# Rebalancing of the last feed-forward pipeline between the scalar and vector engines, and of pair work between batch steps in the weight-folding phase

A Trainium2 kernel in raw Bass, reviewed for correctness before it was run.

## The reference

~~~python
import numpy as np
import jax
import jax.numpy as jnp
def _softmax(x, axis=-1):
    return jax.nn.softmax(x, axis=axis)
def _gelu(x):
    return jax.nn.gelu(x, approximate=True)
def _silu(x):
    return jax.nn.silu(x)
def _sigmoid(x):
    return jax.nn.sigmoid(x)
def _layernorm(x, axis=-1, eps=1e-05):
    m = jnp.mean(x, axis=axis, keepdims=True)
    v = jnp.var(x, axis=axis, keepdims=True)
    return (x - m) / jnp.sqrt(v + eps)
def _scatter_add(tgt, idx, src, axis=0):
    return tgt.at[idx].add(src)
def _segment_sum(src, seg, n):
    return jax.ops.segment_sum(src, seg, n)
kernel_name = 'mk_xattn_ffn_d2_seqx_r8_519b75'
def setup_inputs(seed: int=0):
    np.random.seed(seed)
    _w = jnp.asarray
    def _rec_inputs():
        import jax
        import jax.numpy as jnp
        _rk = jax.random.key(seed)
        x = 0.5 + 0.2887 * jax.random.normal(jax.random.fold_in(_rk, 1), (4, 256, 256), jnp.float32)
        _lenS = 256 - jax.random.randint(jax.random.fold_in(_rk, 7), (4,), 0, max(1, 256 // 4) + 1, jnp.int32)
        _lenS2 = 256 - jax.random.randint(jax.random.fold_in(_rk, 8), (4,), 0, max(1, 256 // 4) + 1, jnp.int32)
        _ctx_512P = jax.random.normal(jax.random.fold_in(_rk, 11), (4, 16, 64), jnp.float32)
        _ctx_512c = jax.random.dirichlet(jax.random.fold_in(_rk, 511), 0.3 * jnp.ones((16,), jnp.float32), (4, 256))
        _ctx_512t = jnp.einsum('bsk,bkd->bsd', _ctx_512c, _ctx_512P)
        _ctx_512t = _ctx_512t * jax.lax.rsqrt(jnp.mean(jnp.square(_ctx_512t)) + 1e-12) * 0.953939
        ctx_512 = -0.000392918 + 0.999932 * (_ctx_512t + 0.3 * jax.random.normal(jax.random.fold_in(_rk, 611), (4, 256, 64), jnp.float32))
        return (x, ctx_512)
    x, ctx_512 = _rec_inputs()
    def _L0_xattn_setup():
        import jax, jax.numpy as jnp
        import numpy as np
        B, N, D = (16, 256, 64)
        H = 4
        TOP_K_RATIO = 0.3
        key = jax.random.key(seed)
        k1, k2, k3, k4 = jax.random.split(key, 4)
        h = jax.random.normal(k1, (B, N, D), dtype=jnp.float32)
        adj_raw = jax.random.uniform(k2, (B, N, N), dtype=jnp.float32)
        lim = 1.0 / np.sqrt(D)
        Wq = jax.random.uniform(k3, (D, D), minval=-lim, maxval=lim, dtype=jnp.float32)
        Wk = jax.random.uniform(k4, (D, D), minval=-lim, maxval=lim, dtype=jnp.float32)
        gamma_raw = jnp.float32(-0.85)
        return {'h': h, 'adj_raw': adj_raw, 'Wq': Wq, 'Wk': Wk, 'gamma_raw': gamma_raw}
    _L0_xattn_all = _L0_xattn_setup()
    _L0_xattn_in = {k: v for k, v in _L0_xattn_all.items() if k in ('Wq', 'Wk', 'gamma_raw')}
    del _L0_xattn_all
    def _L0_ffn_setup():
        import jax, jax.numpy as jnp
        import numpy as np
        H, I, E = (256, 512, 8)
        B, S = (2, 256)
        key = jax.random.key(seed)
        ks = jax.random.split(key, 5)
        scale = 0.02
        return {'hidden_states': jax.random.normal(ks[0], (B, S, H), dtype=jnp.float32), 'router_w': jax.random.normal(ks[1], (H, E), dtype=jnp.float32) * scale, 'gate_w': jax.random.normal(ks[2], (E, H, I), dtype=jnp.float32) * scale, 'up_w': jax.random.normal(ks[3], (E, H, I), dtype=jnp.float32) * scale, 'down_w': jax.random.normal(ks[4], (E, I, H), dtype=jnp.float32) * scale}
    _L0_ffn_all = _L0_ffn_setup()
    _L0_ffn_in = {k: v for k, v in _L0_ffn_all.items() if k in ('router_w', 'gate_w', 'up_w', 'down_w')}
    del _L0_ffn_all
    def _L1_xattn_setup():
        import jax, jax.numpy as jnp
        import numpy as np
        B, S, L = (2, 128, 128)
        DIM_Q, H, K, D_C, D_CQ, R = (256, 16, 128, 64, 192, 64)
        def _rope_tables(length, dim):
            inv = 1.0 / 10000.0 ** (jnp.arange(0, dim, 2, dtype=jnp.float32) / dim)
            f = jnp.arange(length, dtype=jnp.float32)[:, None] * inv[None, :]
            sin = jnp.repeat(jnp.sin(f), 2, axis=-1)
            cos = jnp.repeat(jnp.cos(f), 2, axis=-1)
            return (sin, cos)
        def _rotate_half(x):
            half = x.shape[-1] // 2
            return jnp.concatenate([-x[..., half:], x[..., :half]], axis=-1)
        def _apply_rope(x, sin, cos):
            return x * cos + _rotate_half(x) * sin
        key = jax.random.key(seed)
        ks = jax.random.split(key, 8)
        return {'hidden_q': jax.random.normal(ks[0], (B, S, DIM_Q), jnp.float32), 'kv_c': jax.random.normal(ks[1], (B, L, D_C), jnp.float32), 'Wq': jax.random.normal(ks[2], (H * K, DIM_Q), jnp.float32) / np.sqrt(DIM_Q).astype(np.float32), 'w_kc_q': jax.random.normal(ks[3], (H, K, D_CQ), jnp.float32) / np.sqrt(K).astype(np.float32), 'w_kc_kv': jax.random.normal(ks[4], (H, K, D_C), jnp.float32) / np.sqrt(K).astype(np.float32), 'W_qr': jax.random.normal(ks[5], (H, D_CQ, R), jnp.float32) / np.float32(np.sqrt(D_CQ) * np.sqrt(R)), 'W_kr': jax.random.normal(ks[6], (H, D_C, R), jnp.float32) / np.sqrt(D_C).astype(np.float32), 'Wo': jax.random.normal(ks[7], (DIM_Q, H * K), jnp.float32) / np.sqrt(H * K).astype(np.float32)}
    _L1_xattn_all = _L1_xattn_setup()
    _L1_xattn_in = {k: v for k, v in _L1_xattn_all.items() if k in ('Wq', 'w_kc_q', 'w_kc_kv', 'W_qr', 'W_kr', 'Wo')}
    del _L1_xattn_all
    def _L1_ffn_setup():
        import jax, jax.numpy as jnp
        import numpy as np
        EPS = 1e-05
        def _quant_weight(w):
            scale = jnp.mean(jnp.abs(w)) + EPS
            wq = jnp.clip(jnp.round(w / scale), -1.0, 1.0)
            return (wq, scale)
        def _quant_act(x):
            s = jnp.max(jnp.abs(x), axis=-1, keepdims=True) / 127.0 + EPS
            xq = jnp.clip(jnp.round(x / s), -128.0, 127.0)
            return (xq, s)
        def _qlinear(x, w):
            wq, ws = _quant_weight(w)
            xq, xs = _quant_act(x)
            y = jnp.einsum('bsi,oi->bso', xq, wq)
            return y * xs * ws
        key = jax.random.key(seed)
        k1, k2, k3, k4 = jax.random.split(key, 4)
        H, I = (256, 1024)
        x = jax.random.normal(k1, (4, 512, H), dtype=jnp.float32)
        w_gate = jax.random.normal(k2, (I, H), dtype=jnp.float32) * (1.0 / np.sqrt(H))
        w_up = jax.random.normal(k3, (I, H), dtype=jnp.float32) * (1.0 / np.sqrt(H))
        w_down = jax.random.normal(k4, (H, I), dtype=jnp.float32) * (1.0 / np.sqrt(I))
        return {'x': x, 'w_gate': w_gate, 'w_up': w_up, 'w_down': w_down}
    _L1_ffn_all = _L1_ffn_setup()
    _L1_ffn_in = {k: v for k, v in _L1_ffn_all.items() if k in ('w_gate', 'w_up', 'w_down')}
    del _L1_ffn_all
    return {'x': x, 'ctx_512': ctx_512, 'L0_xattn_Wq': _L0_xattn_in['Wq'], 'L0_xattn_Wk': _L0_xattn_in['Wk'], 'L0_xattn_gamma_raw': _L0_xattn_in['gamma_raw'], 'L0_ffn_router_w': _L0_ffn_in['router_w'], 'L0_ffn_gate_w': _L0_ffn_in['gate_w'], 'L0_ffn_up_w': _L0_ffn_in['up_w'], 'L0_ffn_down_w': _L0_ffn_in['down_w'], 'L1_xattn_Wq': _L1_xattn_in['Wq'], 'L1_xattn_w_kc_q': _L1_xattn_in['w_kc_q'], 'L1_xattn_w_kc_kv': _L1_xattn_in['w_kc_kv'], 'L1_xattn_W_qr': _L1_xattn_in['W_qr'], 'L1_xattn_W_kr': _L1_xattn_in['W_kr'], 'L1_xattn_Wo': _L1_xattn_in['Wo'], 'L1_ffn_w_gate': _L1_ffn_in['w_gate'], 'L1_ffn_w_up': _L1_ffn_in['w_up'], 'L1_ffn_w_down': _L1_ffn_in['w_down']}
def reference(x, ctx_512, L0_xattn_Wq, L0_xattn_Wk, L0_xattn_gamma_raw, L0_ffn_router_w, L0_ffn_gate_w, L0_ffn_up_w, L0_ffn_down_w, L1_xattn_Wq, L1_xattn_w_kc_q, L1_xattn_w_kc_kv, L1_xattn_W_qr, L1_xattn_W_kr, L1_xattn_Wo, L1_ffn_w_gate, L1_ffn_w_up, L1_ffn_w_down):
    import jax
    import jax.numpy as jnp
    def _L0_xattn_ref(h, adj_raw, Wq, Wk, gamma_raw):
        import jax, jax.numpy as jnp
        import numpy as np
        B, N, D = (16, 256, 64)
        H = 4
        TOP_K_RATIO = 0.3
        b, n, dm = h.shape
        d = dm // H
        Q = (h @ Wq.T).reshape(b, n, H, d).transpose(0, 2, 1, 3)
        K = (h @ Wk.T).reshape(b, n, H, d).transpose(0, 2, 1, 3)
        sim = jnp.einsum('bhnd,bhmd->bnm', Q, K) / (jnp.sqrt(jnp.float32(d)) * H)
        k = max(1, int(n * TOP_K_RATIO))
        topk_vals = jax.lax.top_k(sim, k)[0]
        threshold = topk_vals[:, :, -1:]
        sparse_mask = (sim >= threshold).astype(sim.dtype)
        A_learned = jax.nn.sigmoid(sim) * sparse_mask
        A_learned = (A_learned + jnp.swapaxes(A_learned, -1, -2)) * 0.5
        gamma = jax.nn.sigmoid(gamma_raw)
        return (1.0 - gamma) * adj_raw + gamma * A_learned
    def _L0_ffn_ref(hidden_states, router_w, gate_w, up_w, down_w):
        import jax, jax.numpy as jnp
        import numpy as np
        H, I, E = (256, 512, 8)
        B, S = (2, 256)
        hidden_shape = hidden_states.shape
        x = hidden_states.reshape(-1, hidden_shape[-1])
        route = jax.nn.sigmoid(x @ router_w)
        max_ind = jnp.argmax(route, axis=1)
        max_prob = jnp.take_along_axis(route, max_ind[:, None], axis=1)
        out = jnp.zeros_like(x)
        num_experts = gate_w.shape[0]
        for e in range(num_experts):
            mask = (max_ind == e)[:, None]
            h = jax.nn.silu(x @ gate_w[e]) * (x @ up_w[e])
            out = out + jnp.where(mask, h @ down_w[e], 0.0)
        out = out * max_prob
        return out.reshape(hidden_shape)
    def _L1_xattn_ref(hidden_q, kv_c, Wq, w_kc_q, w_kc_kv, W_qr, W_kr, Wo):
        import jax, jax.numpy as jnp
        import numpy as np
        B, S, L = (2, 128, 128)
        DIM_Q, H, K, D_C, D_CQ, R = (256, 16, 128, 64, 192, 64)
        def _rope_tables(length, dim):
            inv = 1.0 / 10000.0 ** (jnp.arange(0, dim, 2, dtype=jnp.float32) / dim)
            f = jnp.arange(length, dtype=jnp.float32)[:, None] * inv[None, :]
            sin = jnp.repeat(jnp.sin(f), 2, axis=-1)
            cos = jnp.repeat(jnp.cos(f), 2, axis=-1)
            return (sin, cos)
        def _rotate_half(x):
            half = x.shape[-1] // 2
            return jnp.concatenate([-x[..., half:], x[..., :half]], axis=-1)
        def _apply_rope(x, sin, cos):
            return x * cos + _rotate_half(x) * sin
        Bv, Sv, _ = hidden_q.shape
        _, Lv, _ = kv_c.shape
        q_hk = (hidden_q @ Wq.T).reshape(Bv, Sv, H, K)
        q_big = jnp.einsum('bshk,hkq->bshq', q_hk, w_kc_q)
        sin_q, cos_q = _rope_tables(Sv, D_CQ)
        q_big = _apply_rope(q_big, sin_q[None, :, None, :], cos_q[None, :, None, :])
        sin_k, cos_k = _rope_tables(Lv, D_C)
        kv_r = _apply_rope(kv_c, sin_k[None], cos_k[None])
        q_r = jnp.einsum('bshq,hqr->bhsr', q_big, W_qr)
        k_r = jnp.einsum('bld,hdr->bhlr', kv_r, W_kr)
        scores = jnp.einsum('bhsr,bhlr->bhsl', q_r, k_r)
        attn = jax.nn.softmax(scores, axis=-1)
        ctx_c = jnp.einsum('bhsl,bld->bhsd', attn, kv_r)
        ctx_lat = jnp.einsum('bhsd,hkd->bhsk', ctx_c, w_kc_kv)
        ctx = ctx_lat.transpose(0, 2, 1, 3).reshape(Bv, Sv, H * K)
        return ctx @ Wo.T
    def _L1_ffn_ref(x, w_gate, w_up, w_down):
        import jax, jax.numpy as jnp
        import numpy as np
        EPS = 1e-05
        def _quant_weight(w):
            scale = jnp.mean(jnp.abs(w)) + EPS
            wq = jnp.clip(jnp.round(w / scale), -1.0, 1.0)
            return (wq, scale)
        def _quant_act(x):
            s = jnp.max(jnp.abs(x), axis=-1, keepdims=True) / 127.0 + EPS
            xq = jnp.clip(jnp.round(x / s), -128.0, 127.0)
            return (xq, s)
        def _qlinear(x, w):
            wq, ws = _quant_weight(w)
            xq, xs = _quant_act(x)
            y = jnp.einsum('bsi,oi->bso', xq, wq)
            return y * xs * ws
        gate = jax.nn.silu(_qlinear(x, w_gate))
        up = _qlinear(x, w_up)
        return _qlinear(gate * up, w_down)
    x = x + _L0_xattn_ref(ctx_512, _layernorm(x, axis=-1), L0_xattn_Wq, L0_xattn_Wk, L0_xattn_gamma_raw)
    x = x + _L0_ffn_ref(_layernorm(x, axis=-1), L0_ffn_router_w, L0_ffn_gate_w, L0_ffn_up_w, L0_ffn_down_w)
    x = x + _L1_xattn_ref(_layernorm(x, axis=-1), ctx_512, L1_xattn_Wq, L1_xattn_w_kc_q, L1_xattn_w_kc_kv, L1_xattn_W_qr, L1_xattn_W_kr, L1_xattn_Wo)
    x = x + _L1_ffn_ref(_layernorm(x, axis=-1), L1_ffn_w_gate, L1_ffn_w_up, L1_ffn_w_down)
    return x
_drawn_inputs = setup_inputs
def setup_inputs(seed=0):
    import zlib
    import numpy as np
    out = dict(_drawn_inputs(seed))
    spreads = {}
    factors = {'L0_ffn_router_w': 4.373,
     'L0_ffn_gate_w': 4.073,
     'L0_ffn_up_w': 4.043,
     'L0_ffn_down_w': 4.047}
    for name, (base, spread) in spreads.items():
        noise = np.random.default_rng([zlib.crc32(name.encode()), seed]).standard_normal(out[name].shape)
        drawn = base * np.exp(spread * noise) if base else spread * noise
        out[name] = jnp.asarray(drawn.astype(out[name].dtype))
    for name, factor in factors.items():
        out[name] = (out[name] * factor).astype(out[name].dtype)
    return out
~~~

## The kernel before

This version passed the check below.

Parts that the change does not touch are left out, as marked.

~~~python
from contextlib import ExitStack
import concourse.bass as bass
from concourse import mybir
from concourse.alu_op_type import AluOpType as ALU
F32 = mybir.dt.float32
BF16 = mybir.dt.bfloat16
U32 = mybir.dt.uint32
I32 = mybir.dt.int32
ACT = mybir.ActivationFunctionType
AX = mybir.AxisListType.X
P = 128
B, N, D = 4, 256, 256
T = B * N // P
HALVES = N // P
C = D // P
DC = 64
TOPK = max(1, int(N * 0.3))
ROUNDS = -(-TOPK // 8)
E, I = 8, 512
SLOTS = T + E - 1
HEADS, HK, QD, R = 16, 128, 192, 64
PAIRS = HEADS // 2
QH = QD // 2
FI = 1024
MAGIC = 1.5 * 2.0 ** 23
LN_EPS = 1e-5
Q_EPS = 1e-5
LOWEST = -3.0e38
HEADS_OF = (range(0, 6), range(6, 11), range(11, HEADS), ())
PAIRS_OF = ((), (0, 1, 2), (3, 4, 5), (6, 7))
def program(nc, x, ctx, w0q, w0k, gamma, router, gate_w, up_w, down_w, w1q, kcq, kckv, wqr, wkr, wo,
            fg, fu, fd, rope_q, rope_k, out, moe_in, moe_out):
    es = ExitStack()
    with es:
        def sb(name, shape, dt=F32):
            return es.enter_context(nc.sbuf_tensor(name, shape, dt))
        def sem(name):
            return es.enter_context(nc.semaphore(name))
        big = sb("big", [P, 3 * 8192])
        gate_sb = big[:, 0:8192].rearrange("p (e c i) -> p e c i", e=E, c=C)
        up_sb = big[:, 8192:16384].rearrange("p (e c i) -> p e c i", e=E, c=C)
        down_sb = big[:, 16384:24576].rearrange("p (e c i) -> p e c i", e=E, c=I // P)
        w1q_sb = big[:, 0:4096].rearrange("p (h m) -> p h m", h=HEADS)
        kcq_sb = big[:, 4096:7168].rearrange("p (h q) -> p h q", h=HEADS)
        wo_sb = big[:, 8192:12288].rearrange("p (c n) -> p c n", c=C)
        kckv_sb = big[:, 12288:13312].rearrange("p (h d) -> p h d", h=HEADS)
        woT_sb = big[:, 13312:14336].rearrange("p (b h m) -> p b h m", b=2, h=2)
        sim = big[:, 16384:18432].rearrange("p (t m) -> p t m", t=T)
        sig = big[:, 18432:20480].rearrange("p (t m) -> p t m", t=T)
        adj = big[:, 20480:22528].rearrange("p (t m) -> p t m", t=T)
        left = big[:, 22528:23040].rearrange("p (b m) -> p b m", b=2)
        asum = big[:, 23040:23552].rearrange("p (b m) -> p b m", b=2)
        ctx_sb = big[:, 23552:24064].rearrange("p (t d) -> p t d", t=T)
        rT = big[:, 24064:24576].rearrange("p (c n) -> p c n", c=C)
        ctxT_all = big[:, 0:8192].rearrange("p (a n) -> p a n", a=PAIRS)
        cosq = big[:, 8192:8960]
        sinq = big[:, 8960:9728]
        m1 = big[:, 16384:17920].rearrange("p (b j n) -> p b j n", b=2, j=3)
        m2 = big[:, 17920:19456].rearrange("p (b j n) -> p b j n", b=2, j=3)
        roped = big[:, 19456:20992].rearrange("p (b j n) -> p b j n", b=2, j=3)
        probsT = big[:, 20992:22016].rearrange("p (k g n) -> p k g n", k=2, g=4)
        qrT = big[:, 22016:22528].rearrange("p (b n) -> p b n", b=2)
        yg = big[:, 0:2048].rearrange("p (t m) -> p t m", t=T)
        kr_all = sb("kr_all", [P, PAIRS, T * P])
        a_all = sb("a_all", [P, PAIRS, C, 2 * QD])
        m_all = sb("m_all", [P, PAIRS, D])
        x_sb = sb("x_sb", [P, T, D])
        ln_sb = sb("ln_sb", [P, T, D])
        lnT = sb("lnT", [P, C, T * P])
        bufA = sb("bufA", [P, T * P])
        bufB = sb("bufB", [P, T * P])
        ctxT = bufA[0:DC, :]
        kvrT = bufB[0:DC, :]
        uT = lnT[0:DC, 0, :]
        wkr_sb = lnT[0:DC, 1, :]
        kvr = sb("kvr", [P, T, DC])
        krope = sb("krope", [P, 2, HALVES, DC])
        ktmp = ln_sb[:, 0:2, :].rearrange("p a m -> p (a m)").rearrange("p (t d) -> p t d", t=T)
        w0q_sb = sb("w0q_sb", [DC, DC])
        w0k_sb = sb("w0k_sb", [DC, DC])
        g_sb = sb("g_sb", [DC, DC])
        router_sb = sb("router_sb", [P, C, E])
        ident = sb("ident", [P, P])
        identb = sb("identb", [P, P], BF16)
        tri = sb("tri", [P, P], BF16)
        ones = sb("ones", [P, P])
        onesb = sb("onesb", [P, P], BF16)
        zero = sb("zero", [P, D])
        m8 = sb("m8", [P, 2, 8])
        spare = sb("spare", [P, 1])
        stats = sb("stats", [P, T, 6])
        mv = sb("mv", [P, T, 2])
        rstd = sb("rstd", [P, T])
        veps = sb("veps", [P, T])
        neghalf = sb("neghalf", [P, T])
        gam = sb("gam", [P, 4])
        route = sb("route", [P, T, E])
        top = sb("top", [P, T])
        first = sb("first", [P, T])
        eq = sb("eq", [P, T, E])
        onehot = sb("onehot", [P, T, E], BF16)
        eminus = sb("eminus", [P, E])
        kslot = sb("kslot", [P, 8])
        slotno = sb("slotno", [P, SLOTS])
        below = sb("below", [P, E, E])
        cmp = sb("cmp", [P, SLOTS * E])
        nslots = sb("nslots", [P, E])
        offs = sb("offs", [P, E])
        ends = sb("ends", [P, E])
        place = sb("place", [P, T, E])
        posf = sb("posf", [P, T])
        pos = sb("pos", [P, T], U32)
        slot_f = sb("slot_f", [P, SLOTS])
        slot_e = sb("slot_e", [P, SLOTS], I32)
        xs = ln_sb[:, 0:3, :]
        silu_g = ln_sb[:, 3:7, :].rearrange("p (b c) m -> p b (c m)", b=2)
        xsT = lnT[:, 0, 0:512].rearrange("p (b m) -> p b m", b=2)
        hid = lnT[:, 1, :].rearrange("p (b m) -> p b m", b=2)
        hidT = bufA[:, :].rearrange("p (b m) -> p b m", b=2)
        ys = bufB[:, 0:512].rearrange("p (b m) -> p b m", b=2)
# ... lines 121 to 129 left out
        FCHUNKS = B * (PAIRS - 2)
        FW = 3 * FI * D // P // FCHUNKS
# ... lines 132 to 141 left out
        qgub = big[:, 11264:11776].bitcast(BF16)
        qguT = big[:, 22528:23552].bitcast(BF16).rearrange("p (b n) -> p b n", b=2)
        fsum = sb("fsum", [P, 3])
        fscale = sb("fscale", [P, 3])
# ... lines 146 to 151 left out
        psum = es.enter_context(nc.psum_tensor("psum", [P, 8, 512], F32))
        ps = [psum[:, i, :] for i in range(8)]
        psb = [ps[i].bitcast(BF16) for i in range(8)]
        names = """x_in0 x_in1 ctx_in w0_in gam_in router_in rope_k_in wkr_in w1q_in kcq_in wo_in kckv_in
            gate_in up_in down_in zero_out ident_ok masks_ok kvr_ok  ctxT_ps ctxT_ok g_ps g_ok uT_ps uT_ok
# ... lines 157 to 164 left out
            fw_in0 fw_in1 fw_in2 fsum_ok ftot_ps fscale_ok fround_ok fclip_ok fq_ok fT_ps fT_ok fT_ok2 stat3_ok gu_ok rstd3_ok
            s_ok  qb_ok qbT_ps qbT_ok g2_ps u2_ps silu2_ok s2_ok  qb2_ok qb2T_ps qb2T_ok
            yd_ps x4_ok""".split()
        S = {n: sem(n) for n in names}
        def link(eng, name, count, ins):
# ... lines 170 to 172 left out
        CTXT_BANK, UT_BANK = (0, 1, 3, 4), (2, 0, 1, 3)
# ... lines 174 to 350 left out
        def _(act):
# ... lines 352 to 385 left out
            for b in range(B):
                for h in HEADS_OF[b]:
# ... lines 388 to 392 left out
                    else:
                        rest = P - QH
                        act.copy(tiles[:, :, :, QH:P], w[:, :, :, 0:rest])
                        act.copy(a_all[:, h // 2, :, 2 * P:3 * P].rearrange("p c (f q) -> p c f q", f=2), w[:, :, :, rest:QH])\
                           .then_inc(S["a_ok"], 1)
                for a in PAIRS_OF[b]:
                    for i in range(2):
                        act.wait_ge(S["kr_ps"], 2 * a + i + 1)
# ... lines 401 to 428 left out
                    act.wait_ge(S[f"ys_out{n2}"], landed)
                act.copy(ys[:, n2, :], ps[6][:, 0:D]).then_inc(S["ys_ok"], 1)
            act.wait_ge(S["scat_out"], 16 * T)
            def step(s, n2, landed):
                silu(s, n2, past(s, 2))
                if past(s, 1):
                    hidden_T(s - 1, 1 - n2, past(s, 3))
                if not (isinstance(s, int) and s == SLOTS - 1):
                    tokens_T(s + 1, 1 - n2, s if past(s, 1) else None)
                if past(s, 1):
                    y_out(s - 1, 1 - n2, landed)
            tokens_T(0, 0, None)
            for s in range(3):
                step(s, s % 2, None)
            with act.Fori(0, (SLOTS - 5) // 2) as g:
                for j in range(2):
                    step(g * 2 + (3 + j), (1 + j) % 2, g * 16 + 16)
            for s in range(SLOTS - 2, SLOTS):
                step(s, s % 2, 16 * ((s - 1) // 2))
            hidden_T(SLOTS - 1, (SLOTS - 1) % 2, True)
            y_out(SLOTS - 1, (SLOTS - 1) % 2, 16 * ((SLOTS - 1) // 2))
            act.activation(spare[:, :], neghalf[:, 0:1], ACT.Exp)
            for b in range(B):
                act.wait_ge(S["ln2T_ps"], b + 1)
                act.copy(lnT[:, :, b * N:(b + 1) * N], ps[(4, 7)[b % 2]].rearrange("p (c m) -> p c m", c=C)).then_inc(S["ln2T_ok"], 1)
            def small_queries_T(s, n2):
                act.wait_ge(S["qr_ps"], s + 1)
                if past(s, 2):
                    act.wait_ge(S["score_ps"], s - 1)
                act.copy(qrT[:, n2, :], ps[2][:, 0:N]).then_inc(S["qrT_ok"], 1)
            def exponentials(s, n2):
                if past(s, 2):
                    act.wait_ge(S["probT_ps1"], s - 1)
                    act.wait_ge(S["rsum_ok"], s * 2 - 2)
                for g in range(4):
                    if g % 2 == 0:
                        act.wait_ge(S["nmax_ok"], s * 2 + (g // 2 + 1))
                    act.activation(probs[:, n2, g, :], ps[4 + g // 2][:, (g % 2) * N:(g % 2 + 1) * N], ACT.Exp,
                                   bias=nmax[:, n2, g:g + 1], accum_out=psums[:, n2, g:g + 1]).then_inc(S["exp_ok"], 1)
            def pair_context_T(s, p, b):
                act.wait_ge(S["ctxT2_ps"], s + 1)
                act.copy(ctxT_all[:, bass.ds(p, 1), b * N:(b + 1) * N].rearrange("p a n -> p (a n)"),
                         ps[3][:, 0:N]).then_inc(S["ctxT2_ok"], 1)
            small_queries_T(0, 0)
            def body(p, odd):
                for b in range(B):
                    s = p * B + b
                    first, final = (isinstance(p, int) and p == k for k in (0, PAIRS - 1))
                    exponentials(s, b % 2)
                    if past(s, 1):
                        pair_context_T(s - 1, p - (1 if b == 0 else 0), (b - 1) % B)
                    if not (final and b == B - 1):
                        small_queries_T(s + 1, (b + 1) % 2)
                    if not isinstance(p, int):
                        act.wait_ge(S["fscale_ok"], 1)
                        at = bass.ds((s - B) * FW, FW)
                        act.activation(fraw[:, at], fraw[:, at], ACT.Copy, scale=finvs[:, bass.ds(s - B, 1)], bias=MAGIC)\
                           .then_inc(S["fround_ok"], 1)
                    act.wait_ge(S["probT_ps0"], s + 1)
                    if past(s, 1):
                        act.wait_ge(S["ctxT2_ps"], s)
                    act.copy(probsT[:, 0].rearrange("p g n -> p (g n)"), ps[6]).then_inc(S["probT_ok0"], 1)
                    if first and b < 3:
                        act.wait_ge(S[f"fw_in{b}"], 16)
                        if b:
                            act.wait_ge(S["fsum_ok"], b)
                        act.activation(fabs, fraw[:, b * 2048:(b + 1) * 2048], ACT.Abs, accum_out=fsum[:, b:b + 1]).then_inc(S["fsum_ok"], 1)
                    if not isinstance(p, int):
                        act.wait_ge(S["fclip_ok"], s - (B - 1))
                        act.activation(fq[:, at], fraw[:, at], ACT.Copy, bias=-MAGIC).then_inc(S["fq_ok"], 1)
            all_pairs(act, body)
            pair_context_T(PAIRS * B - 1, PAIRS - 1, B - 1)
            for k in range(0, 6, 2):
                act.wait_ge(S["fT_ps"], k + 1)
                act.copy(fT[:, k // 2, (k % 2) * FI:(k % 2 + 1) * FI], psb[2 + k][:, :]).then_inc(S["fT_ok"], 1)
            def quantize(src, f32, b16, scale, ready, t, free, done):
                act.wait_ge(S[ready], t + 1)
                link(act, "act_step", n, act.activation(f32, src, ACT.Copy, scale=scale, bias=MAGIC))
                if t:
                    act.wait_ge(S[free], t)
                act.activation(b16, f32, ACT.Copy, bias=-MAGIC).then_inc(S[done], 1)
            def silu_gate(t):
                act.wait_ge(S["g2_ps"], t + 1)
                if t >= 2:
                    act.wait_ge(S["gu_ok"], t - 1)
                act.activation(silu2[:, t % 2, :], psum[:, 0:2, :].rearrange("p a n -> p (a n)"), ACT.Silu,
                               scale=outs[:, t, 0:1]).then_inc(S["silu2_ok"], 1)
            for t in range(-2, T + 1):
                if t + 2 < T:
                    quantize(ln_sb[:, t + 2, :], qtok, qtokb, qinv[:, 0, t + 2:t + 3], "s_ok", t + 2, "qbT_ps", "qb_ok")
                if t >= 1:
                    act.wait_ge(S["qb2T_ps"], t)
                    if t >= 3:
                        act.wait_ge(S["yd_ps"], t - 2)
                    act.copy(qguT[:, (t - 1) % 2, :], psb[5][:, :]).then_inc(S["qb2T_ok"], 1)
                if t + 2 < T:
                    act.wait_ge(S["qbT_ps"], t + 3)
                    if t >= 0:
                        act.wait_ge(S["u2_ps"], t + 1)
                    act.copy(qtokT[:, t % 2, :], psb[4][:, 0:D]).then_inc(S["qbT_ok"], 1)
                if 0 <= t + 1 < T:
                    silu_gate(t + 1)
                if 0 <= t < T:
                    quantize(gu[:, t % 2, :], qgu, qgub, qinv[:, 1, t:t + 1], "s2_ok", t, "qb2T_ps", "qb2_ok")
        @block.vector
        def _(dve):
            n = [0]
            def moments(t, done):
                link(dve, "dve_step", n, dve.bn_stats(stats[:, t, :], x_sb[:, t, :]))
                dve.bn_aggr(mv[:, t, :], stats[:, t, :]).then_inc(S[done], 1)
            for t in range(T):
                if t % 4 == 0:
                    dve.wait_ge(S[f"x_in{t // 4}"], 16)
                moments(t, "stat_ok")
            def top_k(b):
                dve.wait_ge(S["sim_ok"], 2 * b + 2)
                if b:
                    dve.wait_ge(S["adj_ok"], 2 * b)
                at = [None, None]
                for r in range(ROUNDS):
                    for i in range(2):
                        if at[i]:
                            dve.wait_ge(S["dve_step"], at[i])
                        src = sim[:, 2 * b + i, :] if r == 0 else left[:, i, :]
                        dve.max(out=m8[:, i, :], in_=src).then_inc(S["dve_step"], 1)
                        n[0] += 1
                        at[i] = n[0]
                    if r < ROUNDS - 1:
                        for i in range(2):
                            dve.wait_ge(S["dve_step"], at[i])
                            src = sim[:, 2 * b + i, :] if r == 0 else left[:, i, :]
                            dve.match_replace(out=left[:, i, :], in_to_replace=m8[:, i, :], in_values=src,
                                              imm_value=LOWEST).then_inc(S["dve_step"], 1)
                            n[0] += 1
                            at[i] = n[0]
                    if b and r == 5:
                        new_x(b - 1)
                    if b and r == 8:
                        normalize(b - 1)
                dve.wait_ge(S["sig_ok"], b + 1)
                for i in range(2):
                    dve.wait_ge(S["dve_step"], at[i])
                    t = 2 * b + i
                    kth = (TOPK - 1) % 8
                    dve.scalar_tensor_tensor(out=adj[:, t, :], in0=sim[:, t, :], scalar=m8[:, i, kth:kth + 1],
                                             in1=sig[:, t, :], op0=ALU.is_ge, op1=ALU.mult).then_inc(S["adj_ok"], 1)
            def new_x(b):
                dve.wait_ge(S["adjT_ps"], b + 1)
                dve.wait_ge(S["base_ok"], 2 * b + 2)
                dve.wait_ge(S["gam_ok"], 2)
                dve.wait_ge(S["adj_ok"], 2 * b + 2)
                for i in range(2):
                    t = 2 * b + i
                    link(dve, "dve_step", n, dve.tensor_tensor(asum[:, i, :], ps[adjT_bank(b)][:, i * N:(i + 1) * N], adj[:, t, :], ALU.add))
                for i in range(2):
                    t = 2 * b + i
                    dve.scalar_tensor_tensor(out=x_sb[:, t, :], in0=asum[:, i, :], scalar=gam[:, 3:4],
                                             in1=x_sb[:, t, :], op0=ALU.mult, op1=ALU.add).then_inc(S["x1_ok"], 1)
                for i in range(2):
                    t = 2 * b + i
                    dve.wait_ge(S["x1_ok"], t + 1)
                    moments(t, "stat1_ok")
            def normalize(b):
                dve.wait_ge(S["rstd_ok"], b + 1)
                for t in (2 * b, 2 * b + 1):
                    dve.tensor_scalar(ln_sb[:, t, :], x_sb[:, t, :], mv[:, t, 0:1], rstd[:, t:t + 1],
                                      ALU.subtract, ALU.mult).then_inc(S["ln_ok"], 1)
            for b in range(B):
                top_k(b)
            new_x(B - 1)
            normalize(B - 1)
            dve.wait_ge(S["route_ok"], B)
            dve.wait_ge(S["masks_ok"], 1)
            def te(a):
                return a.unsqueeze(2).to_broadcast([P, T, E])
            def over_t(a):
                return a.unsqueeze(1).to_broadcast([P, T, E])
            link(dve, "dve_step", n, dve.tensor_reduce(top[:, :], route[:, :, :], AX, ALU.max))
            link(dve, "dve_step", n, dve.tensor_tensor(eq[:, :, :], route[:, :, :], te(top[:, :]), ALU.is_ge))
            link(dve, "dve_step", n, dve.tensor_tensor(eq[:, :, :], eq[:, :, :], over_t(eminus[:, :]), ALU.mult))
            link(dve, "dve_step", n, dve.tensor_reduce(first[:, :], eq[:, :, :], AX, ALU.min))
# ... lines 610 to 682 left out
            add_experts(1)
            normalize_batch(0)
            add_experts(2)
            normalize_batch(1)
            add_experts(3)
            normalize_batch(2)
            normalize_batch(3)
            dve.wait_ge(S["rope_q_in"], 32)
            rope_products(0, 0)
            rope_products_rest(0, 0)
            rope_products(1, 1)
            rope_products_rest(1, 1)
            def body(p, odd):
                for b in range(B):
                    s, n2 = p * B + b, b % 2
                    last = isinstance(p, int) and p == PAIRS - 1
                    dve.wait_ge(S["score_ps"], s + 1)
                    if past(s, 2):
                        dve.wait_ge(S["exp_ok"], s * 4 - 4)
                    for g in range(2):
                        dve.tensor_reduce(nmax[:, n2, 2 * g:2 * g + 2], ps[4 + g].rearrange("p (t n) -> p t n", t=2),
                                          AX, ALU.max, negate=True).then_inc(S["nmax_ok"], 1)
                    if not (last and b >= B - 2):
                        rope_products(s + 2, n2)
                    if b == 0 and not last:
                        stage_query_weights(p + 1, 1 - odd)
                    for i in range(2):
                        h = slice(2 * i, 2 * i + 2)
                        dve.wait_ge(S["exp_ok"], s * 4 + (2 * i + 2))
                        dve.reciprocal(rsum[:, n2, h], psums[:, n2, h]).then_inc(S["rsum_ok"], 1)
                        dve.wait_ge(S["rsum_ok"], s * 2 + (i + 1))
                        dve.tensor_tensor(probs[:, n2, h, :], probs[:, n2, h, :],
                                          rsum[:, n2, h].unsqueeze(2).to_broadcast([P, 2, N]), ALU.mult).then_inc(S["probs_ok"], 1)
                    if not (last and b >= B - 2):
                        rope_products_rest(s + 2, n2)
                    if isinstance(p, int) and p == 0 and b == B - 1:
                        dve.wait_ge(S["ftot_ps"], 1)
                        link(dve, "dve_step", n, dve.tensor_scalar(fscale[:, :], ps[3][:, N:N + 3], 1.0 / (FI * D), Q_EPS, ALU.mult, ALU.add))
                        link(dve, "dve_step", n, dve.reciprocal(finv[:, :], fscale[:, :]))
                        dve.tensor_copy(finvs[:, :].rearrange("p (w c) -> p w c", w=3),
                                        finv[:, :].unsqueeze(2).to_broadcast([P, 3, FCHUNKS // 3])).then_inc(S["fscale_ok"], 1)
                    if not isinstance(p, int):
                        dve.wait_ge(S["fround_ok"], s - (B - 1))
                        at = bass.ds((s - B) * FW, FW)
                        dve.tensor_scalar(fraw[:, at], fraw[:, at], MAGIC + 1.0, MAGIC - 1.0, ALU.min, ALU.max).then_inc(S["fclip_ok"], 1)
                    dve.wait_ge(S["probT_ps1"], s + 1)
                    if past(s, 1):
                        dve.wait_ge(S["ctxT2_ps"], s)
                    dve.tensor_copy(probsT[:, 1].rearrange("p g n -> p (g n)"), ps[7]).then_inc(S["probT_ok1"], 1)
            all_pairs(dve, body)
            def add_attention(t):
                dve.wait_ge(S["o_ps"], t + 1)
                dve.tensor_tensor(x_sb[:, t, :], x_sb[:, t, :], ps[o_bank(t)][:, 0:D], ALU.add).then_inc(S["x3_ok"], 1)
                dve.wait_ge(S["x3_ok"], t + 1)
                moments(t, "stat3_ok")
            def row_scale(k, t):
                link(dve, "dve_step", n, dve.tensor_scalar(qs[:, k, t:t + 1], amax[:, k, t:t + 1], 1.0 / 127.0, Q_EPS, ALU.mult, ALU.add))
                dve.reciprocal(qinv[:, k, t:t + 1], qs[:, k, t:t + 1])
                w = slice(0, 2) if k == 0 else slice(2, 3)
                return dve.tensor_scalar(outs[:, t, w], fscale[:, w], qs[:, k, t:t + 1], None, ALU.mult)
            def scale_tokens(t):
                dve.wait_ge(S["rstd3_ok"], t + 1)
                link(dve, "dve_step", n, dve.tensor_scalar(ln_sb[:, t, :], x_sb[:, t, :], mv[:, t, 0:1], rstd[:, t:t + 1],
                                                           ALU.subtract, ALU.mult))
                link(dve, "dve_step", n, dve.tensor_reduce(amax[:, 0, t:t + 1], ln_sb[:, t, :], AX, ALU.max, apply_absolute_value=True))
                row_scale(0, t).then_inc(S["s_ok"], 1)
            def hidden(t):
                dve.wait_ge(S["silu2_ok"], t + 1)
                dve.wait_ge(S["u2_ps"], t + 1)
                dve.scalar_tensor_tensor(
                    out=gu[:, t % 2, :], in0=psum[:, 2:4, :].rearrange("p a n -> p (a n)"), scalar=outs[:, t, 1:2],
                    in1=silu2[:, t % 2, :], op0=ALU.mult, op1=ALU.mult).then_inc(S["gu_ok"], 1)
                dve.wait_ge(S["gu_ok"], t + 1)
                link(dve, "dve_step", n, dve.tensor_reduce(amax[:, 1, t:t + 1], gu[:, t % 2, :], AX, ALU.max, apply_absolute_value=True))
                row_scale(1, t).then_inc(S["s2_ok"], 1)
            def last_x(t):
                dve.wait_ge(S["yd_ps"], t + 1)
                dve.scalar_tensor_tensor(out=x_sb[:, t, :], in0=ps[6][:, 0:D], scalar=outs[:, t, 2:3],
                                         in1=x_sb[:, t, :], op0=ALU.mult, op1=ALU.add).then_inc(S["x4_ok"], 1)
            add_attention(0)
            add_attention(1)
            scale_tokens(0)
            for k in range(1, 6, 2):
                dve.wait_ge(S["fT_ps"], k + 1)
                dve.tensor_copy(fT[:, k // 2, (k % 2) * FI:(k % 2 + 1) * FI], psb[2 + k][:, :]).then_inc(S["fT_ok2"], 1)
            for t in range(-1, T + 2):
                if t + 2 < T:
                    scale_tokens(t + 2)
                if 0 <= t < T:
                    hidden(t)
                if t >= 2:
                    last_x(t - 2)
                if t + 3 < T:
                    add_attention(t + 3)
        @block.tensor
        def _(pe):
            pe.wait_ge(S["w0_in"], 32)
            pe.matmul(ps[2][0:DC, 0:DC], w0q_sb[:, :], w0k_sb[:, :], start=True, stop=True).then_inc(S["g_ps"], 1)
            pe.wait_ge(S["ident_ok"], 2)
            pe.wait_ge(S["ctx_in"], 16)
            for b in range(B):
                for i in range(HALVES):
                    mm = pe.transpose(ps[CTXT_BANK[b]][0:DC, i * P:(i + 1) * P], ctx_sb[:, 2 * b + i, :], ident[:, :])
                mm.then_inc(S["ctxT_ps"], 1)
            pe.wait_ge(S["g_ok"], 1)
            for b in range(B):
                pe.wait_ge(S["ctxT_ok"], b + 1)
                pe.matmul(ps[UT_BANK[b]][0:DC, 0:N], g_sb[:, :], ctxT[:, b * N:(b + 1) * N], start=True, stop=True)\
                  .then_inc(S["uT_ps"], 1)
                pe.wait_ge(S["uT_ok"], b + 1)
                for t in (2 * b, 2 * b + 1):
                    if t >= 3:
                        pe.wait_ge(S["sim_ok"], t - 2)
                    pe.matmul(ps[5 + t % 3][:, 0:N], uT[:, t * P:(t + 1) * P], ctxT[:, b * N:(b + 1) * N],
                              start=True, stop=True).then_inc(S["sim_ps"], 1)
            pe.wait_ge(S["kvr_ok"], B)
            for t in range(T):
                mm = pe.transpose(ps[t // 4][0:DC, (t % 4) * P:(t % 4 + 1) * P], kvr[:, t, :], ident[:, :])
            mm.then_inc(S["kvrT_ps"], 1)
            pe.wait_ge(S["kvrT_ok"], 2)
            pe.wait_ge(S["w1q_in"], 16)
            pe.wait_ge(S["kcq_in"], 16)
            def query_weights(h):
                if h >= 2:
                    pe.wait_ge(S["a_ok"], h - 1)
                for c in range(C):
                    mm = pe.matmul(ps[h % 2][:, c * QD:(c + 1) * QD], w1q_sb[:, h, c * P:(c + 1) * P], kcq_sb[:, h, :],
                                   start=True, stop=True)
                mm.then_inc(S["a_ps"], 1)
            def keys(a):
                for i in range(2):
                    if a:
                        pe.wait_ge(S["kr_ok"], 2 * a - 1 + i)
                    pe.matmul(ps[3 + i][:, :], wkr_sb[:, a * P:(a + 1) * P], kvrT[:, 512 * i:512 * i + 512],
                              start=True, stop=True).then_inc(S["kr_ps"], 1)
            def out_weights_T(a):
                if a >= 2:
                    pe.wait_ge(S["woT_ok"], a - 1)
                for g in range(2):
                    for c in range(C):
                        at = g * D + c * P
                        mm = pe.transpose(ps[5 + a % 2][:, at:at + P], wo_sb[:, c, (2 * a + g) * HK:(2 * a + g + 1) * HK], ident[:, :])
                mm.then_inc(S["woT_ps"], 1)
            def out_weights(a):
                pe.wait_ge(S["woT_ok"], a + 1)
                if a:
                    pe.wait_ge(S["m_ok"], a)
                for g in range(2):
                    mm = pe.matmul(ps[7][g * DC:(g + 1) * DC, 0:D], kckv_sb[:, 2 * a + g, :], woT_sb[:, a % 2, g, :],
                                   start=True, stop=True)
                mm.then_inc(S["m_ps"], 1)
            def router(b):
                if b == 0:
                    pe.wait_ge(S["router_in"], 16)
                pe.wait_ge(S["ln_ok"], 2 * b + 2)
                if b:
                    pe.wait_ge(S["route_ok"], b)
                for c in range(C):
                    for i in range(HALVES):
                        at = c * N + i * P
                        mm = pe.transpose(ps[2][:, at:at + P], ln_sb[:, 2 * b + i, c * P:(c + 1) * P], ident[:, :])
                mm.then_inc(S["lnT_ps"], 1)
                pe.wait_ge(S["lnT_ok"], b + 1)
                for i in range(HALVES):
                    for c in range(C):
                        mm = pe.matmul(ps[2][:, i * E:(i + 1) * E], rT[:, c, i * P:(i + 1) * P], router_sb[:, c, :],
                                       start=(c == 0), stop=(c == C - 1))
                mm.then_inc(S["logit_ps"], 1)
            def adjacency_T(b):
                pe.wait_ge(S["adj_ok"], 2 * b + 2)
                if b == B - 1:
                    pe.wait_ge(S["m_ok"], PAIRS)
                elif b:
                    pe.wait_ge(S["route_ok"], b)
                for i in range(2):
                    for j in range(2):
                        mm = pe.transpose(ps[adjT_bank(b)][:, i * N + j * P:i * N + (j + 1) * P],
                                          adj[:, 2 * b + j, i * P:(i + 1) * P], ident[:, :])
                mm.then_inc(S["adjT_ps"], 1)
            pe.wait_ge(S["wkr_in"], 16)
            pe.wait_ge(S["sim_ok"], T)
            for b in range(B):
                for h in HEADS_OF[b]:
                    query_weights(h)
                for a in PAIRS_OF[b]:
                    keys(a)
                    if a == 0:
# ... lines 870 to 1065 left out
            for w in range(3):
                for k in range(2):
                    if (w, k) == (0, 1):
                        pe.wait_ge(S["ctxT2_ok"], PAIRS * B)
                    for j in range(8):
# ... lines 1071 to 1074 left out
                        at += w * FI * D // P
                        mm = pe.transpose(psb[2 + 2 * w + k][:, j * P:(j + 1) * P], fq[:, at:at + P], identb[:, :])
                    mm.then_inc(S["fT_ps"], 1)
            def hidden_T2(t):
                pe.wait_ge(S["qb2_ok"], t + 1)
                if t:
                    pe.wait_ge(S["qb2T_ok"], t)
                for c in range(FI // P):
                    mm = pe.transpose(psb[5][:, c * P:(c + 1) * P], qgub[:, c * P:(c + 1) * P], identb[:, :])
                mm.then_inc(S["qb2T_ps"], 1)
            def tokens_T2(t):
                pe.wait_ge(S["qb_ok"], t + 1)
                if t:
                    pe.wait_ge(S["qbT_ok"], t)
                for c in range(C):
                    mm = pe.transpose(psb[4][:, c * P:(c + 1) * P], qtokb[:, c * P:(c + 1) * P], identb[:, :])
                mm.then_inc(S["qbT_ps"], 1)
            def gate_up(t):
# ... lines 1093 to 1101 left out
            def down2(t):
                pe.wait_ge(S["qb2T_ok"], t + 1)
                if t:
                    pe.wait_ge(S["x4_ok"], t)
                for c in range(FI // P):
                    mm = pe.matmul(ps[6][:, 0:D], qguT[:, t % 2, c * P:(c + 1) * P], wdT[:, c, :],
                                   start=(c == 0), stop=(c == FI // P - 1))
                mm.then_inc(S["yd_ps"], 1)
            for t in range(-1, T + 1):
                if t + 3 < T:
# ... lines 1112 to 1139 left out
_INS = ['x', 'ctx_512', 'L0_xattn_Wq', 'L0_xattn_Wk', 'L0_xattn_gamma_raw', 'L0_ffn_router_w', 'L0_ffn_gate_w',
        'L0_ffn_up_w', 'L0_ffn_down_w', 'L1_xattn_Wq', 'L1_xattn_w_kc_q', 'L1_xattn_w_kc_kv', 'L1_xattn_W_qr',
        'L1_xattn_W_kr', 'L1_xattn_Wo', 'L1_ffn_w_gate', 'L1_ffn_w_up', 'L1_ffn_w_down']
def kernel(**inputs):
# ... lines 1144 to 1149 left out
    for name in _INS:
# ... lines 1151 to 1154 left out
        args.append(nc.dram_tensor(f"in_{name}_dram", a.shape, _mybir.dt.from_np(a.dtype), kind="ExternalInput").ap())
    for name, a in (("rope_q", _rope_queries()), ("rope_k", _np.stack(_rope(N, DC)))):
        arrays[f"in_{name}_dram"] = a
        args.append(nc.dram_tensor(f"in_{name}_dram", a.shape, _mybir.dt.float32, kind="ExternalInput").ap())
    args.append(nc.dram_tensor("out_0_dram", (B, N, D), _mybir.dt.float32, kind="ExternalOutput").ap())
    for name in ("moe_in", "moe_out"):
        args.append(nc.dram_tensor(name, (SLOTS * P, D), _mybir.dt.float32, kind="Internal").ap())
# ... lines 1162 to 1165 left out
~~~

## The change

The final quantized feed-forward drains with the scalar engine on the critical path. The last two PSUM-to-SBUF copies of the transposed hidden activations therefore move to the vector engine, with `ON_DVE` setting how many. In the earlier weight-folding phase, head pair 6 moves from batch step 3 to batch step 2 through `PAIRS_OF`, so less work remains before the last adjacency transpose. The arithmetic and buffers stay the same, and the existing semaphores carry the handover.

~~~diff
--- before.py
+++ after.py
@@ -25,10 +25,11 @@
 MAGIC = 1.5 * 2.0 ** 23
 LN_EPS = 1e-5
 Q_EPS = 1e-5
 LOWEST = -3.0e38
+ON_DVE = 2
 HEADS_OF = (range(0, 6), range(6, 11), range(11, HEADS), ())
-PAIRS_OF = ((), (0, 1, 2), (3, 4, 5), (6, 7))
+PAIRS_OF = ((), (0, 1, 2), (3, 4, 5, 6), (7,))
 def program(nc, x, ctx, w0q, w0k, gamma, router, gate_w, up_w, down_w, w1q, kcq, kckv, wqr, wkr, wo,
             fg, fu, fd, rope_q, rope_k, out, moe_in, moe_out):
     es = ExitStack()
     with es:
@@ -515,9 +516,9 @@
                                scale=outs[:, t, 0:1]).then_inc(S["silu2_ok"], 1)
             for t in range(-2, T + 1):
                 if t + 2 < T:
                     quantize(ln_sb[:, t + 2, :], qtok, qtokb, qinv[:, 0, t + 2:t + 3], "s_ok", t + 2, "qbT_ps", "qb_ok")
-                if t >= 1:
+                if 1 <= t <= T - ON_DVE:
                     act.wait_ge(S["qb2T_ps"], t)
                     if t >= 3:
                         act.wait_ge(S["yd_ps"], t - 2)
                     act.copy(qguT[:, (t - 1) % 2, :], psb[5][:, :]).then_inc(S["qb2T_ok"], 1)
@@ -769,8 +770,12 @@
                 if t + 2 < T:
                     scale_tokens(t + 2)
                 if 0 <= t < T:
                     hidden(t)
+                if T - ON_DVE < t <= T:
+                    dve.wait_ge(S["qb2T_ps"], t)
+                    dve.wait_ge(S["yd_ps"], t - 2)
+                    dve.tensor_copy(qguT[:, (t - 1) % 2, :], psb[5][:, :]).then_inc(S["qb2T_ok"], 1)
                 if t >= 2:
                     last_x(t - 2)
                 if t + 3 < T:
                     add_attention(t + 3)
~~~

## The check

The check is the build for the chip, then a run in the instruction-level simulator with its race detector on. The run must end, and the outputs must be finite and agree with the reference within bounds. The ways it can end:

A. it passes
B. a data race: two accesses to the same memory (SBUF, PSUM or DRAM) that nothing orders, a PSUM bank conflict among them
C. a semaphore race: a wait that different increments can meet, or an increment or clear that is not ordered with a wait and can change what the wait sees
D. deadlock or hang: instructions wait on each other for ever, whether the build finds the cycle, the simulator stops, or the run times out
E. NaN or inf turns up in an output or on the way
F. wrong values: finite, but they differ from the reference by more than the check allows
G. a read of memory that was never written or still holds another tile's data, or an access out of bounds
H. the build refuses the kernel: no space, an operand or instruction that the hardware rules do not allow, or a check of the builder such as low-precision accumulation
I. the chip stops the program with an error

## The review, before the run

**Coverage of the moved copy.** T is 8 and `ON_DVE` is 2. ACT keeps `1 <= t <= T - ON_DVE`, which is t = 1..6 (tiles 0..5). DVE takes `T - ON_DVE < t <= T`, which is t = 7, 8 (tiles 6, 7). The DVE loop runs over -1..9, so both trips occur. `qb2T_ok` still reaches 8.

**`qb2T_ok` with two producers.** ACT makes increments 1..6 and DVE makes 7 and 8. DVE's first copy waits `qb2T_ps` ≥ 7, which comes from `hidden_T2(6)`. That function first waited `qb2T_ok` ≥ 6, so every ACT increment precedes the first DVE one. The second copy waits `qb2T_ps` ≥ 8, behind `hidden_T2(7)`, which needs `qb2T_ok` ≥ 7. No PE wait can be met by increments in two different orders.

**`qguT` slots.** Tile 6 overwrites the slot of tile 4, and DVE waits `yd_ps` ≥ 5, which is `down2(4)`. Tile 7 overwrites tile 5's slot behind `yd_ps` ≥ 6. `down2` waited for the earlier ACT copy, so write-after-write across the two engines is ordered too.

**PSUM bank 5.** `hidden_T2(7)` rewrites `psb[5]` only after `qb2T_ok` ≥ 7, which DVE's copy of tile 6 provides. ACT no longer reads the bank by then. A bf16 PSUM read into bf16 SBUF on DVE already occurs in the `fT` copies. Both sides are [128, 1024].

**Deadlock at the tail.**
- DVE trip 7 runs `hidden(7)` first. It needs `gate_up(7)` and `silu_gate(7)`, and ACT issues the latter in its trip 6. Neither depends on the copy of tile 6.
- ACT trip 7 quantizes `gu` tile 7 once `s2_ok` is 8 and `qb2T_ps` is 7.
- DVE then copies tile 6 and runs `last_x(5)`. That needs `down2(5)`, whose `x4_ok` ≥ 5 came from DVE trip 6.
- DVE trip 8 copies tile 7 before `last_x(6)`. `hidden_T2(7)` needs `qb2_ok` 8 and `qb2T_ok` 7, and `down2(6)` needs `x4_ok` 6. All of these are already produced, so either PE order of those two works.

**Least trusted place: scratch `qgu`.** Until now ACT's wait on `qb2T_ps` ≥ t, made for its copy, came before `quantize` of tile t. It also proved that the previous second activation had finished reading `qgu`. At t = 7 that wait is gone. Only `s2_ok` ≥ 8 precedes the first activation, which writes `qgu`. The wait on `free` comes between the two activations and protects only `qgub`.

`s2_ok` 8 does not imply that tile 6's second activation has completed. `silu_gate(7)`, which feeds `hidden(7)`, comes before it on ACT. What remains is a write after a read by consecutive instructions of one engine. The Trainium skill's PSUM page says the ScalarE queue is strict FIFO. Its VectorE page reports the same-engine hazard as read-after-write, and this code guards that with `link`.

Accumulating matmuls overwrite one PSUM range with no semaphore between them, so some same-engine order is accepted. Against that, `top_k` waits `adj_ok` before rewriting `m8`, which is a guard of this very kind. The author also waits where order already holds, as with `fsum_ok` before `fabs`, so this is weak evidence. In-order reading makes the reuse safe, but a strict detector could object.

**`PAIRS_OF`.** Pairs 0..7 still appear once each, in order. The visible ACT and PE loops both iterate the same tuple. `keys`, `out_weights_T` and `out_weights` count by `a`, not by batch. All heads are done by step 2. `adjacency_T(3)` still waits `m_ok` ≥ 8 with pair 7 ahead of it. The work of pair 6 needs nothing from the step-2 tails it now precedes. The omitted PE and ACT lines could hide a batch-based count, but nothing visible suggests one.

**Numerics.** The moved copies carry integers already held in bf16, so values are unchanged.

Chances: A 0.73, B 0.17, C 0.02, D 0.04, E 0.005, F 0.015, G 0.01, H 0.005, I 0.005.

Forecast: A

## The result

The version failed with a data race.

~~~text
RaceCondition: Single-core race (core 0)
WRITE(big) without proper synchronization with prior op READ(big) which is Activation instruction #486, but this WRITE is only synchronized with Activation instructions through #485.
Prior Instruction I-1771 : ACT Activation wait:S[qb2T_ps]>=6 out=[dt.bfloat16@big_set+22528:[[49152, 128], [1, 1024]]] in=[dt.float32@big_set+10240:[[24576, 128], [1, 1024]], -12582912, 1, 0] func=ActivationFunctionType.Copy  update:S[qb2_ok]++1
Current Instruction I-1773 : ACT Activation wait:S[s2_ok]>=8 out=[dt.float32@big_set+10240:[[24576, 128], [1, 1024]]] in=[dt.float32@big_set+13824:[[24576, 128], [1, 1024]], 12582912, dt.float32@qinv_set+15:[[16, 128], [1, 1]], 0] func=ActivationFunctionType.Copy  update:S[act_step]++1
~~~

## The repair

A later version passed the same check. Against the failing version:

~~~diff
--- before.py
+++ after.py
@@ -498,18 +498,20 @@
                         act.wait_ge(S["fclip_ok"], s - (B - 1))
                         act.activation(fq[:, at], fraw[:, at], ACT.Copy, bias=-MAGIC).then_inc(S["fq_ok"], 1)
             all_pairs(act, body)
             pair_context_T(PAIRS * B - 1, PAIRS - 1, B - 1)
             for k in range(0, 6, 2):
                 act.wait_ge(S["fT_ps"], k + 1)
                 act.copy(fT[:, k // 2, (k % 2) * FI:(k % 2 + 1) * FI], psb[2 + k][:, :]).then_inc(S["fT_ok"], 1)
             def quantize(src, f32, b16, scale, ready, t, free, done):
                 act.wait_ge(S[ready], t + 1)
+                if t:
+                    act.wait_ge(S[done], t)
                 link(act, "act_step", n, act.activation(f32, src, ACT.Copy, scale=scale, bias=MAGIC))
                 if t:
                     act.wait_ge(S[free], t)
                 act.activation(b16, f32, ACT.Copy, bias=-MAGIC).then_inc(S[done], 1)
             def silu_gate(t):
                 act.wait_ge(S["g2_ps"], t + 1)
                 if t >= 2:
                     act.wait_ge(S["gu_ok"], t - 1)
                 act.activation(silu2[:, t % 2, :], psum[:, 0:2, :].rearrange("p a n -> p (a n)"), ACT.Silu,
~~~

## Why

The fault is a write-after-read on the fp32 scratch `qgu`, between two consecutive calls of `quantize` on the scalar engine.

Each call issues two activations. The first, `act.activation(f32, src, ACT.Copy, scale=scale, bias=MAGIC)`, writes `qgu`. The second, `act.activation(b16, f32, ACT.Copy, bias=-MAGIC).then_inc(S[done], 1)`, reads `qgu` and writes `qgub`. All hidden tiles share one `qgu`, so the first activation of tile t must come after the second activation of tile t-1 has finished reading.

Before the change, a line outside `quantize` gave that order. ACT waited `act.wait_ge(S["qb2T_ps"], t)` for its copy out of `psb[5]`, earlier in the same trip. At t = 7, `qb2T_ps` ≥ 7 comes from `hidden_T2(6)`. That function begins with `pe.wait_ge(S["qb2_ok"], t + 1)`, that is `qb2_ok` ≥ 7, which tile 6's second activation raises. The copy's wait therefore also proved that tile 6's read of `qgu` was complete.

The new guard `if 1 <= t <= T - ON_DVE:` stops at t = 6. The wait for t = 7 moved to DVE together with the copy. ACT's order is now:

1. In trip 6, after the copy of tile 5, `silu_gate(7)` comes first, then both activations of tile 6.
2. In trip 7, nothing comes before `quantize` of tile 7, since `silu_gate` is skipped and there are no tokens left.

Only `s2_ok` ≥ 8 stands before the write. DVE raises it in `hidden(7)`, whose scalar-engine input is `silu2_ok` ≥ 8, issued before tile 6's quantization. DVE's own new wait for `qb2T_ps` ≥ 7 comes after `hidden(7)` in its trip, so `s2_ok` cannot carry it. `hidden(7)` also waits `u2_ps` ≥ 8 from `gate_up(7)`, whose lines are left out; the message shows that this path does not supply the order either. The wait `qb2T_ps` inside `quantize` stands between the two activations and protects `qgub` only.

The message matches. The prior instruction waits `S[qb2T_ps]>=6` and updates `S[qb2_ok]`, so it is tile 6's second activation. The current one waits `S[s2_ok]>=8` and uses `qinv_set+15`, which is `qinv[:, 1, 7]` (8 + 7), so it is tile 7's first. Both name `big_set+10240`. The prior read is #486 and the known order reaches #485. That fits the linked first activation of tile 6, though the body of `link` is left out.

Tile 7 is the only exposed tile. Trips 1 to 6 keep the wait on ACT, and trip 8 quantizes nothing.

The repair adds, before the first activation, `if t:` and `act.wait_ge(S[done], t)`. For tile 7 this is `qb2_ok` ≥ 7, raised by the very instruction that reads `qgu`. It orders the write after the read's completion, so it is a real cure for the missing order. It cannot add a deadlock, because ACT issued that increment earlier in its own stream.

For hidden tiles 1 to 6 the new wait is redundant. It is also redundant for the token calls, where `act.wait_ge(S["qbT_ps"], t + 3)` in the previous trip already covers the reuse of `qtok`.

The repair leaves `PAIRS_OF`, `ON_DVE` and the DVE copy as they were, and the repaired version passed. None of them therefore had to change; what was missing was the order that ACT lost when its wait left with the copy. Setting `ON_DVE = 1` would also keep the t = 7 wait on ACT (not run).

The evidence does not show wrong values from the race. The run stopped at the detector.

## On a chip

Nothing shown settles whether the chip would be harmed. The Trainium skill's "PSUM — Partial Sum Buffer" page calls the ScalarE queue strict FIFO, which favours safety here, while "ScalarE: Activation LUTs" says back-to-back ACTIVATEs overlap by about 93 ns. The stale data that the VectorE page measured between two instructions of one engine is read-after-write, so harm from this write-after-read is neither shown nor excluded.

## The review in hindsight

The review found the exact place. It named `qgu` at t = 7, the lost `qb2T_ps` wait, and that "`s2_ok` 8 does not imply that tile 6's second activation has completed". It still forecast A, with 0.17 for B.

The step that went wrong is "In-order reading makes the reuse safe, but a strict detector could object." The race detector is part of the check, so a hardware argument could not close the suspicion. No line of code supplied the order.

The support was thin: "Accumulating matmuls overwrite one PSUM range with no semaphore between them, so some same-engine order is accepted." That is accumulation by TensorE in PSUM, and it says nothing about an activation overwriting SBUF that the previous one reads.

The better evidence was set aside as weak. `top_k` has `dve.wait_ge(S["adj_ok"], 2 * b)`, where DVE waits for its own earlier reader of `m8` before rewriting it. `quantize` itself wraps its first activation in `link`, so program order on one engine was not being relied on there, though that pair is a read after a write.

## What to carry to other kernels

When an instruction and its wait move to another engine, list everything that wait ordered on the old engine, including scratch buffers used later in the same trip. A single-buffered scratch that its own engine both reads and rewrites needs a wait that proves its last reader has completed, directly or through another engine, or an explicit drain of that engine between the read and the rewrite, because this race detector did not accept program order alone for such a write after a read on ScalarE. Put that wait in the helper that owns the scratch, as the repair did, so that it does not depend on a neighbour's wait.
